# A change to a kernel

A Trainium2 kernel in raw Bass. Each change is traced through the code before it is run; then its result is given, and at the end why.

## The inputs

From the reference program:

~~~python
kernel_name = 'mk_lm_tower_d4_tok_ids1024_r4_df70fe'
~~~

The reference program's inputs, by name, type and shape:

~~~text
x: int32 [4, 512]
L0_tok_embeddings: float32 [8000, 256]
L0_attn_Wq: float32 [256, 256]
L0_attn_Wk: float32 [64, 256]
L0_attn_Wv: float32 [64, 256]
L0_attn_Wo: float32 [256, 256]
L0_attn_q_gamma: float32 [64]
L0_attn_k_gamma: float32 [64]
L0_ffn_norm1_w: float32 [256]
L0_ffn_w1: float32 [1024, 256]
L0_ffn_act_scale: float32 [1]
L0_ffn_act_bias: float32 [1]
L0_ffn_norm2_w: float32 [1024]
L0_ffn_w2: float32 [256, 1024]
L1_attn_Wq1: float32 [256, 256]
L1_attn_Wq2: float32 [256, 256]
L1_attn_Wk1: float32 [256, 256]
L1_attn_Wk2: float32 [256, 256]
L1_attn_Wv: float32 [256, 512]
L1_attn_Wc: float32 [512, 256]
L1_attn_lq1: float32 [16, 16]
L1_attn_lk1: float32 [16, 16]
L1_attn_lq2: float32 [16, 16]
L1_attn_lk2: float32 [16, 16]
L1_ffn_w_gate: float32 [768, 256]
L1_ffn_w_up: float32 [768, 256]
L1_ffn_w_down: float32 [256, 768]
L2_attn_Wq: float32 [256, 512]
L2_attn_Wkv: float32 [256, 1024]
L2_attn_Wo: float32 [512, 256]
L2_attn_bo: float32 [256]
L2_attn_rel_emb: float32 [32, 8]
L2_ffn_w_gate: float32 [704, 256]
L2_ffn_w_up: float32 [704, 256]
L2_ffn_w_down: float32 [256, 704]
L3_attn_Wq: float32 [256, 256]
L3_attn_bq: float32 [256]
L3_attn_Wk: float32 [256, 256]
L3_attn_bk: float32 [256]
L3_attn_Wv: float32 [256, 256]
L3_attn_bv: float32 [256]
L3_attn_Wo: float32 [256, 256]
L3_attn_bo: float32 [256]
L3_ffn_W_fc: float32 [1024, 256]
L3_ffn_ln_w: float32 [1024]
L3_ffn_ln_b: float32 [1024]
L3_ffn_W_proj: float32 [256, 1024]
~~~

## The kernel

This version passes the check below. Parts that the changes do not touch are left out, as marked.

~~~python
from contextlib import ExitStack
import numpy as np
import concourse.bass as bass
from concourse import mybir
F32 = mybir.dt.float32
BF16 = mybir.dt.bfloat16
I32 = mybir.dt.int32
ALU = mybir.AluOpType
ACT = mybir.ActivationFunctionType
AX = mybir.AxisListType
RMAX = bass.bass_isa.ReduceOp.max
RADD = bass.bass_isa.ReduceOp.add
P = 128
BATCH = 4
SEQ = 512
TOK = BATCH * SEQ
D = 256
KT = D // P
TPB = SEQ // P
NT = TOK // P
VOCAB = 8000
NEG = -1e30
MAGIC = 1.5 * 2.0 ** 23
LN_EPS = 1e-5
class Chain:
    def __init__(self, eng, sem, base=0):
        self.eng, self.sem, self.base, self.n = eng, sem, base, 0
    def __call__(self, ins):
        self.n += 1
        ins.then_inc(self.sem, 1)
        self.eng.wait_ge(self.sem, self.base + self.n)
class Space:
    def __init__(self, nc, stack, tag):
        self.nc, self.stack, self.tag = nc, stack, tag
    def sb(self, name, shape, dt=F32):
        return self.stack.enter_context(self.nc.sbuf_tensor(f"{self.tag}_{name}", shape, dt))
    def ps(self, name, shape, dt=F32):
        return self.stack.enter_context(self.nc.psum_tensor(f"{self.tag}_{name}", shape, dt))
    used = []
    def sem(self, name):
        sem = self.stack.enter_context(self.nc.semaphore(f"{self.tag}_{name}"))
        Space.used.append(sem.num)
        return sem
# ... lines 44 to 57 left out
def bcast(ap, axis, shape):
    return ap.unsqueeze(axis).to_broadcast(shape)
# ... lines 60 to 99 left out
        one = bass.ds(i, 1)
        return dve.tensor_scalar(out, h[:, one, :].rearrange("p a d -> p (a d)"), self.mean[:, one],
                                 self.rstd[:, one], ALU.subtract, ALU.mult)
def project_heads(nc, tag, h, ident, ones, v_all, q_dram, k_dram, w, kind):
    with ExitStack() as stack:
# ... lines 105 to 166 left out
        with nc.Block() as block:
# ... lines 168 to 181 left out
            def _(dve):
# ... lines 183 to 204 left out
                def norm_rotate(b):
                    c = Chain(dve, rot_chain, b * NORM_ROPE_STEPS)
                    dve.wait_ge(sq_ready, b + 1)
                    c(dve.tensor_reduce(ss[:], sq[:], AX.X, ALU.add))
# ... lines 209 to 212 left out
                    c(dve.tensor_tensor(raw[:], raw[:], bcast(rr[:], 3, [P, TPB, 5, 64]), ALU.mult))
                    c(dve.tensor_tensor(raw[:], raw[:], bcast(gamma[:], 1, [P, TPB, 5, 64]), ALU.mult))
                    x0, x1 = raw[:, :, :, 0:64:2], raw[:, :, :, 1:64:2]
                    cc = bcast(cos[:], 2, [P, TPB, 5, 32])
                    sn = bcast(sin[:], 2, [P, TPB, 5, 32])
# ... lines 218 to 228 left out
                def body(b, last):
# ... lines 230 to 242 left out
                    for f, (_, scale, _, rows, _) in enumerate(mats):
# ... lines 244 to 246 left out
                        dve.scalar_tensor_tensor(out=rest[0:rows, f % 2, :], in0=src,
                                                 scalar=scale,
# ... lines 249 to 259 left out
            def _(act):
# ... lines 261 to 273 left out
                def body(b, last):
# ... lines 275 to 292 left out
                    if rope:
                        for f, (_, scale, _, _, bs) in enumerate(mats):
# ... lines 295 to 307 left out
                    for f, (_, scale, _, rows, _) in enumerate(mats):
# ... lines 309 to 315 left out
                        act.activation(parts[0:rows, f % 4, 0, :], src, ACT.Copy,
                                       scale=scale).then_inc(high_ready, 1)
# ... lines 318 to 380 left out
def attend(nc, tag, h, ident, ident_bf, ones, masks, v_all, q_dram, k_dram, w, a):
# ... lines 382 to 387 left out
    QR, QC, KC = (P, 3, 2) if wide else (96, 1, 1)
    PAIRS = ((0, 0), (1, 0), (2, 1)) if wide else ((0, 0),)
    if a["window"]:
        key_tiles = [list(range(max(0, qb - 1), qb + 1)) for qb in range(TPB)]
    else:
        key_tiles = [list(range(0, qb + 1)) for qb in range(TPB)]
    QB = [TPB - 1 - j for j in range(TPB)]
    NK = [len(key_tiles[qb]) * P for qb in QB]
    OFF = [sum(NK[:j]) for j in range(TPB)]
    SEEN = [(kb * P, P * (1 + max(qb for qb in range(TPB) if kb in key_tiles[qb]))) for kb in range(TPB)]
    KU = 1 if shared else U
    BY_ACT = ((0, 1), (2,), (), ()) if biased else ((0,), (2,), (), ())
    BY_DVE = ((), (), (3,), ()) if biased else ((), (1,), (3,), ())
    with ExitStack() as stack:
        s = Space(nc, stack, tag)
        whole = a.get("whole", False)
        SLOTS = BATCH if whole else 1
        qs = s.sb("qs", [P, QC, SLOTS * U, SEQ], BF16)
        ks = s.sb("ks", [P, KC, SLOTS * KU, SEQ], BF16)
# ... lines 407 to 418 left out
        s_ps = s.ps("s_ps", [P, TPB, SEQ])
# ... lines 420 to 447 left out
        o_ready, v_ready, taken, backed = s.sem("o_ready"), s.sem("v_ready"), s.sem("taken"), s.sem("backed")
# ... lines 449 to 458 left out
        if wide:
            for c, (lo, hi) in enumerate(((0, 0), (1, 1), (0, 2))):
                q_moves += [(0, c, lo, 0), (64, c, hi, 0)]
            for c, (lo, hi) in enumerate(((0, 1), (2, 0))):
                k_moves += [(0, c, lo, 0), (64, c, hi, 0)]
# ... lines 464 to 467 left out
        def moves_of(dst, dram, moves, b, g, units):
            for row, c, x, m in moves:
                hs = units // maps
                at = (b if whole else 0) * (KU if dst is ks else U) + g * units
                to = dst[row:row + d, c, at + m:at + units:maps, :]
# ... lines 473 to 483 left out
        with nc.Block() as block:
            @block.sync
            def _(sp):
                def stacks(b, first):
                    for g in range(NG):
                        if not first:
                            sp.wait_ge(scored, (b - 1) * (U * TPB) + (g + 1) * UG * TPB)
                        if not shared:
                            for to, src in moves_of(ks, k_dram, k_moves, b, g, UG):
                                sp.dma_start(to, src).then_inc(q_in[g], 16)
                        for to, src in moves_of(qs, q_dram, q_moves, b, g, UG):
                            sp.dma_start(to, src).then_inc(q_in[g], 16)
                    if shared:
                        if not first:
                            sp.wait_ge(scored, b * (U * TPB))
                        for to, src in moves_of(ks, k_dram, k_moves, b, 0, 1):
                            sp.dma_start(to, src).then_inc(k_in, 16)
                stacks(0, True)
                if whole:
                    for b in range(1, BATCH):
                        for dst, dram, moves, n in ((ks, k_dram, k_moves, KU), (qs, q_dram, q_moves, U)):
# ... lines 505 to 509 left out
            def walk(eng, turn, arrive=None):
                groups = [(g * PG, (g + 1) * PG) for g in range(NG)] if arrive else [(0, U // 2)]
                def pairs(b, g, lo, hi):
# ... lines 513 to 517 left out
                    if hi - lo == 1:
                        halves(lo)
                    elif hi > lo:
                        with eng.Fori(lo, hi) as pair:
                            halves(pair)
                for g, (lo, hi) in enumerate(groups):
# ... lines 524 to 528 left out
                    pairs(0, g, lo + (g == 0), hi)
                with eng.Fori(1, BATCH) as b:
                    for g, (lo, hi) in enumerate(groups):
                        pairs(b, g, lo, hi)
                turn(BATCH, 0, 0, False, True, True)
                turn(BATCH, 0, 1, False, False, True)
            def turned_tiles(j):
                qb = QB[j]
                k0, n = key_tiles[qb][0], len(key_tiles[qb])
                return (pt[:, k0:k0 + n, qb * P:(qb + 1) * P],
# ... lines 539 to 552 left out
            def _(pe):
                def weigh(v, sub):
# ... lines 555 to 558 left out
                    for kb, (lo, hi) in enumerate(SEEN):
                        ins = pe.matmul(o_ps[0:dv + 1, 0, lo:hi], v_now[:, sub, kb, :], pt[:, kb, lo:hi],
                                        start=(kb == 0), stop=(kb == TPB - 1), skip_group_check=True)
                    ins.then_inc(weighed, 1)
                def turn_back(v):
# ... lines 564 to 566 left out
                    for qb in range(1, TPB):
                        ins = pe.transpose(o_ps[:, 1, qb * (dv + 1):(qb + 1) * (dv + 1)],
                                           o_t[:, qb * P:(qb + 1) * P], ident[0:dv + 1, 0:dv + 1])
                    ins.then_inc(backed, 1)
                def turn(b, pair, sub, score, work, late):
                    both = b * (U // 2) + pair
                    u = both * 2 + sub
                    if score:
                        at = both if whole else pair
                        one = bass.ds(at * 2 + sub, 1)
# ... lines 577 to 579 left out
                    for j, qb in enumerate(QB):
# ... lines 581 to 587 left out
                        if score:
                            out = s_ps[:, j, 0:NK[j]]
                            k0 = key_tiles[qb][0] * P
                            for n, (qc, kc) in enumerate(PAIRS):
                                lhs = qs[0:QR, qc, one, qb * P:(qb + 1) * P].rearrange("p a t -> p (a t)")
                                rhs = ks[0:QR, kc, kone, k0:k0 + NK[j]].rearrange("p a t -> p (a t)")
                                ins = pe.matmul(out, lhs, rhs, start=(n == 0), stop=(biased and n == len(PAIRS) - 1),
                                                skip_group_check=True)
                            if not biased:
                                if a["window"] and len(key_tiles[qb]) == 2:
                                    pe.matmul(out[:, 0:P], ident_bf[:], masks[:, 1, :], start=False, stop=False,
                                              skip_group_check=True)
                                ins = pe.matmul(out[:, NK[j] - P:NK[j]], ident_bf[:], masks[:, 0, :],
                                                start=False, stop=True, skip_group_check=True)
# ... lines 602 to 616 left out
                with pe.Fori(0, BATCH) as b:
                    def product(t):
                        pe.wait_ge(o_copied, b * TPB + t + 1)
                        pe.wait_ge(y_added, b * TPB)
                        if w.get("bo") is not None:
                            pe.matmul(s_ps[:, t, 0:D], ones[0:1, :], bo[:], start=True, stop=False)
                        for c in range(NCH):
                            ins = pe.matmul(s_ps[:, t, 0:D], ot[:, t % 2, c * P:(c + 1) * P], wo[:, c, :],
                                            start=(c == 0 and w.get("bo") is None), stop=(c == NCH - 1))
                        ins.then_inc(y_done, 1)
                    pe.wait_ge(o_ready, b + 1)
# ... lines 628 to 637 left out
            def _(act):
# ... lines 639 to 644 left out
                def turn(b, pair, sub, score, work, late):
# ... lines 646 to 651 left out
                    for j in range(TPB):
                        if work:
                            for step in BY_ACT[j]:
                                move(u - 1, step)
                        if score:
# ... lines 657 to 659 left out
                            src = summed[:, OFF[j]:OFF[j] + NK[j]] if biased else s_ps[:, j, 0:NK[j]]
# ... lines 661 to 674 left out
            def _(dve):
                CH = 2 if maps == 1 else 4
                def finish(both, sub):
# ... lines 678 to 685 left out
                    weight = bcast(inv[:, sub, :], 2, [P, TPB, dv])
# ... lines 687 to 697 left out
                def turn(b, pair, sub, score, work, late):
                    both = b * (U // 2) + pair
                    u = both * 2 + sub
                    for j in range(TPB):
                        if work:
                            for step in BY_DVE[j]:
                                move(u - 1, step)
                        if score:
                            src = s_ps[:, j, 0:NK[j]]
# ... lines 707 to 716 left out
                            dve.tensor_reduce(top[:, sub, j:j + 1], src, AX.X, ALU.max,
                                              negate=True).then_inc(maxed, 1)
                    if late:
                        finish(both - 1, sub)
                if maps == 2:
# ... lines 722 to 725 left out
                    dve.tensor_reduce(lam_sum[:], lam_prod[:], AX.X, ALU.add).then_inc(lam_ready, 1)
                    dve.wait_ge(lam_exped, 1)
                    c(dve.tensor_tensor(lam_once[:], lam_exp[:, 0, :], lam_exp[:, 1, :], ALU.subtract))
                    c(dve.tensor_scalar(lam[:], bcast(lam_once[:], 1, [P, BATCH, heads]), w["lambda_init"],
# ... lines 730 to 734 left out
                def stage(b):
# ... lines 736 to 738 left out
                    if maps == 2:
                        c = Chain(dve, g_chain, b * GROUP_STEPS + LAM_STEPS)
                        shape = [P, TPB * heads, dv]
                        dve.wait_ge(o_ready, b)
                        c(dve.tensor_reduce(g_mean[:], y, AX.X, ALU.add))
                        c(dve.tensor_scalar(g_mean[:], g_mean[:], 1.0 / dv, None, ALU.mult))
                        c(dve.tensor_tensor(y, y, bcast(g_mean[:], 2, shape), ALU.subtract))
                        c(dve.tensor_tensor(g_sq, y, y, ALU.mult))
                        c(dve.tensor_reduce(g_var[:], g_sq, AX.X, ALU.add))
# ... lines 748 to 753 left out
                        dve.tensor_tensor(dst, o[:, heads_of],
                                          bcast(g_mean[:].rearrange("p (h q) -> p h q", q=TPB), 3,
                                                [P, heads, TPB, dv]), ALU.mult).then_inc(o_ready, 1)
                        assert c.n == GROUP_STEPS, c.n
                    else:
                        dve.wait_ge(o_turned, b * TPB)
                        dve.tensor_copy(dst, o[:, heads_of]).then_inc(o_ready, 1)
                def add(b):
                    for t in range(TPB):
                        dve.wait_ge(y_done, b * TPB + t + 1)
                        row = h[:, bass.ds(b * TPB + t, 1), :].rearrange("p a d -> p (a d)")
                        dve.tensor_tensor(row, row, s_ps[:, t, 0:D], ALU.add).then_inc(y_added, 1)
# ... lines 766 to 770 left out
def attend_turned(nc, tag, h, ident, ident_bf, ones, masks, v_all, q_dram, k_dram, m_dram, w, a):
# ... lines 772 to 776 left out
    ROWS = 96
    GU, RING, LEAD = 8, a["ring"], 6
    GP = GU // 2
# ... lines 780 to 790 left out
    with ExitStack() as stack:
        s = Space(nc, stack, tag)
        qs = s.sb("qs", [P, RING, GU, SEQ], BF16)
        ks = s.sb("ks", [P, RING, GU, SEQ], BF16)
        pt = s.sb("pt", [P, NB, 2, WIDE])
        top = s.sb("top", [P, 2, GU * TPB])
        m_parts = s.sb("m_parts", [GU * TPB, 2, 2, P], BF16)
        o_t = s.sb("o_t", [P, SEQ])
        inv = s.sb("inv", [P, CU, TPB])
        o = s.sb("o", [P, BATCH * heads, TPB, dv])
        both = s.sb("both", [P, 2, TPB, dv])
# ... lines 802 to 807 stand in the diff
        if w.get("bo") is not None:
            bo = s.sb("bo", [1, D])
        if maps == 2:
            lam_less = s.sb("lam_less", [P, heads])
            lam_once = s.sb("lam_once", [P, heads])
            lam_in = s.sb("lam_in", [P, 4, heads, 16])
            lam_prod = s.sb("lam_prod", [P, 2, heads, 16])
# ... lines 815 to 821 left out
        stack_in = [s.sem(f"stack_in{r}") for r in range(RING)]
        m_in = [s.sem(f"m_in{r}") for r in range(RING)]
        ready, blank, ones_set = s.sem("loaded"), s.sem("blank"), s.sem("ones_set")
        scored, maxed, m_turned = s.sem("scored"), s.sem("maxed"), s.sem("m_turned")
        m_high, m_mid, m_out = s.sem("m_high"), s.sem("m_mid"), s.sem("m_out")
        st_done, exped, masked = s.sem("st_done"), s.sem("exped"), s.sem("masked")
# ... lines 828 to 834 stand in the diff
        if w.get("bo") is not None:
            loads.append((bo[:], w["bo"]))
        if maps == 2:
            for n, src in enumerate(w["lam"]):
                loads.append((lam_in[:, n].rearrange("p h e -> p (h e)"), src))
        def moves_of(dst, dram, order, g):
# ... lines 841 to 863 left out
        with nc.Block() as block:
            @block.sync
            def _(sp):
                def load(g):
                    if g >= RING:
                        sp.wait_ge(st_done, 6 * GP * (g - RING + 1))
                    for to, src in moves_of(ks, k_dram, K_PARTS, g):
                        sp.dma_start(to, src).then_inc(stack_in[g % RING], 16)
                    for to, src in moves_of(qs, q_dram, Q_PARTS, g):
                        sp.dma_start(to, src).then_inc(stack_in[g % RING], 16)
                def maxima(g):
                    at = m_dram[:, g, :]
                    sp.wait_ge(m_high, g + 1)
                    sp.wait_ge(m_mid, g + 1)
                    sp.dma_start(at.rearrange("x (r q) -> r x q", q=P), m_parts[:, g % 2]).then_inc(m_out, 16)
                    sp.wait_ge(m_out, 16 * (g + 1))
                    sp.dma_start(qs[ROWS:ROWS + 2, g % RING], at.rearrange("x (u t) -> x u t", t=SEQ)).then_inc(
                        m_in[g % RING], 16)
                for g in range(RING):
                    load(g)
                for g in range(NG):
                    maxima(g)
                    if g >= 1 and g - 1 + RING < NG:
# ... lines 887 to 892 stand in the diff
                    for half, diagonal in enumerate((slice(0, 5, 4), slice(7, 10, 2))):
                        for u in range(2):
                            tiles = row[:, u, diagonal, :]
                            pool.wait_ge(exped, 6 * p + 3 + 2 * half + u)
                            pool.affine_select(out=tiles, in_=tiles, compare_op=ALU.is_ge, fill=0.0, base=0,
                                               pattern=[[0, 2], [1, P]], channel_multiplier=-1).then_inc(masked, 1)
            @block.tensor
            def _(pe):
                def score(t, step):
                    n, g, pl = 3 * t + step, t // GP, t % GP
                    slot = n % 2 * 2
                    if step == 0 and pl == 0:
                        pe.wait_ge(stack_in[g % RING], 16 * PER_GROUP * (g // RING + 1))
                    if n >= 2:
                        pe.wait_ge(maxed, n - 1)
                    if step == 0 and pl == 1 and g >= 1:
                        pe.wait_ge(m_mid, g)
                    tiles = ((2, 0, 384),), ((1, 0, 256), (0, 256, 384)), ((3, 0, 512),)
# ... lines 911 to 924 stand in the diff
                    pe.wait_ge(maxed, 3 * GP * (g + 1))
                    slot = (3 * t + 1) % 2 * 2
                    pe.transpose(s_ps[0:GU * TPB, slot, 384:512], top[:, g % 2, :], ident[:]).then_inc(m_turned, 1)
                def turned_scores(p, i):
                    n, g = 6 * p + i, p // GP
                    at = g % RING, 2 * (p % GP) + i % 2
                    if i == 0 and p == 0:
# ... lines 932 to 936 left out
                    for kb in ((0,), (1,), (2, 3))[i // 2]:
                        lo = 256 if kb == 3 else 0
                        ins = pe.matmul(st_ps[:, n % 2, lo:lo + (TPB - kb) * P],
                                        ks[0:ROWS + 2, at[0], at[1], kb * P:(kb + 1) * P],
                                        qs[0:ROWS + 2, at[0], at[1], kb * P:SEQ], start=(kb < 3), stop=True,
                                        skip_group_check=True)
                    ins.then_inc(st_done, 1)
                def weigh(c, kb):
# ... lines 945 to 951 left out
                    for n in range(CU):
                        p = CL * c + n // 2
                        b, head = p // PB, p % PB * 2 // maps + (n % 2 if maps == 1 else 0)
                        ins = pe.matmul(o_ps[n * STRIP:n * STRIP + E, c % 2, kb * P:SEQ],
                                        v_all[:, b * TPB + kb, head, :],
                                        pt[:, p % NB, n % 2, OFF[kb]:OFF[kb] + (TPB - kb) * P],
                                        start=(kb == 0), stop=(kb == TPB - 1), skip_group_check=True)
                    if kb == TPB - 1:
                        ins.then_inc(weighed, 1)
                def turn_back(c):
                    pe.wait_ge(taken, c + 1)
                    for qb in range(TPB):
                        ins = pe.transpose(o_ps[:, c % 2, qb * P:qb * P + HIGH], o_t[0:HIGH, qb * P:(qb + 1) * P],
# ... lines 965 to 996 left out
                with pe.Fori(0, BATCH) as b:
                    def product(t):
                        pe.wait_ge(o_copied, b * TPB + t + 1)
                        pe.wait_ge(y_added, b * TPB)
                        if w.get("bo") is not None:
                            pe.matmul(s_ps[:, t, 0:D], ones[0:1, :], bo[:], start=True, stop=False)
                        for c in range(NCH):
                            ins = pe.matmul(s_ps[:, t, 0:D], ot[:, t % 2, c * P:(c + 1) * P], wo[:, c, :],
                                            start=(c == 0 and w.get("bo") is None), stop=(c == NCH - 1))
                        ins.then_inc(y_done, 1)
                    pe.wait_ge(o_ready, b + 1)
# ... lines 1008 to 1017 left out
            def _(act):
# ... lines 1019 to 1023 left out
                def exponent(p, i):
# ... lines 1025 to 1028 left out
                    lo, hi = ((0, 512), (512, 896), (896, 1280))[i // 2]
                    act.activation(pt[:, p % NB, i % 2, lo:hi], st_ps[:, n % 2, 0:hi - lo], ACT.Exp).then_inc(exped, 1)
# ... lines 1031 to 1048 left out
                with act.Fori(0, BATCH) as b:
                    if maps == 2:
                        act.wait_ge(var_ready, b + 1)
                        act.activation(g_std[:], g_var[:], ACT.Sqrt).then_inc(std_ready, 1)
                    for t in range(TPB):
                        act.wait_ge(o_turned, b * TPB + t + 1)
                        act.activation(ot[:, t % 2, :], st_ps[:, t % 2, 0:HD], ACT.Copy).then_inc(o_copied, 1)
# ... lines 1056 to 1061 stand in the diff
                    for m in range(2):
                        c(dve.tensor_tensor(lam_prod[:, m], lam_in[:, 2 * m], lam_in[:, 2 * m + 1], ALU.mult))
                    dve.tensor_reduce(lam_sum[:], lam_prod[:], AX.X, ALU.add).then_inc(lam_ready, 1)
                    dve.wait_ge(lam_exped, 1)
                    c(dve.tensor_tensor(lam_once[:], lam_exp[:, 1, :], lam_exp[:, 0, :], ALU.subtract))
                    c(dve.tensor_scalar(lam_less[:], lam_once[:], -w["lambda_init"], None, ALU.add))
                    LAM_STEPS, GROUP_STEPS = c.n, 7
                def maximum(t, step):
                    n, g, pl = 3 * t + step, t // GP, t % GP
                    slot = n % 2 * 2
                    if step == 0 and pl == 0 and g >= 2:
                        dve.wait_ge(m_turned, g - 1)
# ... lines 1074 to 1081 stand in the diff
                    turned = s_ps[0:GU * TPB, (3 * t + 1) % 2 * 2, 384:512]
                    dve.wait_ge(m_turned, g + 1)
                    if g >= 2:
                        dve.wait_ge(m_out, 16 * (g - 1))
                    dve.tensor_copy(m_parts[:, g % 2, 0, :], turned).then_inc(m_high, 1)
                    dve.wait_ge(m_high, g + 1)
                    dve.tensor_tensor(m_parts[:, g % 2, 1, :], turned,
                                      m_parts[:, g % 2, 0, :], ALU.subtract).then_inc(m_mid, 1)
                def finish(c):
# ... lines 1091 to 1096 left out
                    weight = bcast(inv[:], 3, [P, CU, TPB, dv])
# ... lines 1098 to 1122 left out
                def stage(b):
# ... lines 1124 to 1126 left out
                    if maps == 2:
                        c = Chain(dve, g_chain, b * GROUP_STEPS + LAM_STEPS)
                        shape = [P, TPB * heads, dv]
                        dve.wait_ge(o_ready, b)
                        c(dve.tensor_reduce(g_mean[:], y, AX.X, ALU.add))
                        c(dve.tensor_scalar(g_mean[:], g_mean[:], 1.0 / dv, None, ALU.mult))
                        c(dve.tensor_tensor(y, y, bcast(g_mean[:], 2, shape), ALU.subtract))
                        c(dve.tensor_tensor(g_sq, y, y, ALU.mult))
                        c(dve.tensor_reduce(g_var[:], g_sq, AX.X, ALU.add))
# ... lines 1136 to 1141 left out
                        dve.tensor_tensor(dst, o[:, heads_of],
                                          bcast(g_mean[:].rearrange("p (h q) -> p h q", q=TPB), 3,
                                                [P, heads, TPB, dv]), ALU.mult).then_inc(o_ready, 1)
                        assert c.n == GROUP_STEPS, c.n
                    else:
                        dve.wait_ge(o_turned, b * TPB)
                        dve.tensor_copy(dst, o[:, heads_of]).then_inc(o_ready, 1)
                def add(b):
                    for t in range(TPB):
                        dve.wait_ge(y_done, b * TPB + t + 1)
                        row = h[:, bass.ds(b * TPB + t, 1), :].rearrange("p a d -> p (a d)")
                        dve.tensor_tensor(row, row, s_ps[:, t, 0:D], ALU.add).then_inc(y_added, 1)
# ... lines 1154 to 1158 left out
def attend_wide(nc, tag, h, ident, ones, v_all, q_dram, k_dram, table, w, a):
# ... lines 1160 to 1163 left out
    RING = a["ring"]
# ... lines 1165 to 1167 left out
    KU = 1 if shared else 2
    PAIRS = ((0, 0), (1, 0), (2, 1))
    LARGE = 3e38
    keys = [list(range(max(0, qb - 1) if window else 0, qb + 1)) for qb in range(TPB)]
    NK = [len(k) * P for k in keys]
    rows = [[qb for qb in range(TPB) if kb in keys[qb]] for kb in range(TPB)]
# ... lines 1174 to 1177 left out
    OFF = [sum(NK[:qb]) for qb in range(TPB)]
    AT = [P * sum(len(r) for r in rows[:kb]) for kb in range(TPB)]
    WIDE = sum(NK)
    SPAN = table.shape[2]
    with ExitStack() as stack:
        s = Space(nc, stack, tag)
        qs = s.sb("qs", [P, 3, RING, 2, SEQ], BF16)
        ks = s.sb("ks", [P, 2, RING, KU, SEQ], BF16)
# ... lines 1186 to 1194 left out
        s_ps = s.ps("s_ps", [P, 3, SEQ])
# ... lines 1196 to 1210 left out
        def moves_of(p):
            b, first, r = p // PB, p % PB * 2, p % RING
            here = slice(b * SEQ, (b + 1) * SEQ)
            for c, parts in enumerate(((0, 1), (2, 0))):
                for half, x in enumerate(parts):
                    lo = 0 if shared else first * d
                    yield ks[half * d:(half + 1) * d, c, r], k_dram[x, lo:lo + KU * d, here].rearrange(
                        "(h e) t -> e h t", e=d)
            for c, parts in enumerate(((0, 0), (1, 1), (0, 2))):
                for half, x in enumerate(parts):
                    yield qs[half * d:(half + 1) * d, c, r], q_dram[x, first * d:(first + 2) * d, here].rearrange(
# ... lines 1222 to 1226 left out
        with nc.Block() as block:
# ... lines 1228 to 1235 left out
            def _(pool):
                if window:
                    pool.memset(table[:], 0.0).then_inc(masked, 1)
                    pool.wait_ge(masked, 1)
                    pool.affine_select(out=table[:, 0, :], in_=table[:, 0, :], compare_op=ALU.is_ge, fill=NEG, base=0,
                                       pattern=[[1, SPAN]], channel_multiplier=-1).then_inc(masked, 1)
                    pool.wait_ge(masked, 2)
                    pool.affine_select(out=table[:, 0, :], in_=table[:, 0, :], compare_op=ALU.is_ge, fill=NEG, base=P,
                                       pattern=[[-1, SPAN]], channel_multiplier=1).then_inc(masked, 1)
            @block.tensor
            def _(pe):
                def score(p, k):
# ... lines 1248 to 1252 left out
                    at = 0
                    for qb in STEPS[k % NS]:
                        for j, (qc, kc) in enumerate(PAIRS):
                            ins = pe.matmul(s_ps[:, n % 3, at:at + NK[qb]], qs[:, qc, p % RING, u, qb * P:(qb + 1) * P],
                                            ks[:, kc, p % RING, u % KU, keys[qb][0] * P:keys[qb][0] * P + NK[qb]],
                                            start=(j == 0 and at == 0), stop=(j == 2), skip_group_check=True)
                        at += NK[qb]
                    ins.then_inc(scored, 1)
                def turn(p, k):
# ... lines 1262 to 1266 left out
                    at = 0
                    for kb in GROUPS[k % NS]:
                        for qb in rows[kb]:
                            lo = OFF[qb] + (kb - keys[qb][0]) * P
                            ins = pe.transpose(t_ps[:, n % 2, at:at + P], probs[:, (2 * p + u) % 4, lo:lo + P],
                                               ident[:])
                            at += P
                    ins.then_inc(turned, 1)
                def weigh(p, kb):
# ... lines 1276 to 1280 left out
                    for u in range(2):
                        head = 0 if shared else p % PB * 2 + u
                        n = len(rows[kb]) * P
                        ins = pe.matmul(o_ps[u * dv:(u + 1) * dv, p % 2, rows[kb][0] * P:rows[kb][0] * P + n],
                                        v_all[:, p // PB * TPB + kb, head, 0:dv], pt[:, p % 2, u, AT[kb]:AT[kb] + n],
                                        start=(kb == 0), stop=(kb == TPB - 1), skip_group_check=True)
                    if kb == TPB - 1:
                        ins.then_inc(weighed, 1)
                def turn_back(p):
                    pe.wait_ge(taken, p + 1)
                    for qb in range(TPB):
                        ins = pe.transpose(o_ps[:, p % 2, qb * P:(qb + 1) * P], o_t[:, qb * P:(qb + 1) * P], ident[:])
# ... lines 1293 to 1330 left out
            def _(act):
                for to, src in loads:
                    act.dma_start(to, src).then_inc(ready, 16)
                def exponent(p, k):
# ... lines 1335 to 1338 left out
                    for qb in STEPS[k % NS]:
                        row = probs[:, (2 * p + u) % 4, OFF[qb]:OFF[qb] + NK[qb]]
                        act.activation(row, row, ACT.Exp, bias=top[:, p % 2, u, qb:qb + 1], scale=-1.0,
                                       accum_out=sums[:, p % 4, u, qb:qb + 1]).then_inc(exped, 1)
# ... lines 1343 to 1374 left out
            def _(dve):
                def add(p, k):
# ... lines 1377 to 1384 left out
                    at = 0
                    for qb in STEPS[k % NS]:
                        head = 0 if table.shape[1] == 1 else p % PB * 2 + u
                        ins = dve.tensor_tensor_reduce(
                            out=probs[:, (2 * p + u) % 4, OFF[qb]:OFF[qb] + NK[qb]], in0=s_ps[:, n % 3, at:at + NK[qb]],
                            in1=table[:, head, SPAN - NK[qb]:SPAN], scale=-1.0, scalar=LARGE, op0=ALU.add, op1=ALU.min,
                            accum_out=top[:, p % 2, u, qb:qb + 1])
                        at += NK[qb]
# ... lines 1393 to 1402 left out
                def finish(p):
# ... lines 1404 to 1412 left out
                    dve.tensor_tensor(
                        o[:, b % 2, :, p % PB * P:(p % PB + 1) * P].rearrange("p q (u e) -> p q u e", u=2),
                        o_ps[:, p % 2, :].rearrange("p (q u e) -> p q u e", q=TPB, u=2),
                        bcast(inv[:].rearrange("p u q -> p q u"), 3, [P, TPB, 2, dv]), ALU.mult).then_inc(finished, 1)
# ... lines 1417 to 1431 left out
def to_ternary(eng, c, wf, scale, out):
    c(eng.tensor_scalar(wf, wf, scale, MAGIC, ALU.mult, ALU.add))
    c(eng.tensor_scalar(wf, wf, -MAGIC, 1.0, ALU.add, ALU.min))
    return eng.tensor_scalar(out, wf, -1.0, None, ALU.max)
def ffn0(nc, h, ident_bf, a):
    H = 1024
    HT = H // P
    with ExitStack() as stack:
# ... lines 1440 to 1472 left out
        with nc.Block() as block:
# ... lines 1474 to 1485 left out
            def _(dve):
# ... lines 1487 to 1495 left out
                for n, wf in enumerate((w1f, w2f)):
                    dve.tensor_reduce(sums[:, n:n + 1], wf[:], AX.XY, ALU.add,
# ... lines 1498 to 1509 left out
                def front(i):
# ... lines 1511 to 1514 left out
                    c(dve.tensor_reduce(top[:, 0:1], xn[:], AX.X, ALU.max, apply_absolute_value=True))
# ... lines 1516 to 1523 left out
                def middle(i, late):
# ... lines 1525 to 1529 left out
                    c(dve.tensor_reduce(top[:, 1:2], weighed[:], AX.X, ALU.max, apply_absolute_value=True))
# ... lines 1531 to 1555 left out
            def _(act):
# ... lines 1557 to 1563 left out
                def activate(i):
# ... lines 1565 to 1567 left out
                    act.activation(hidden[:], f_ps[:], ACT.Relu, scale=relu_scale[:]).then_inc(relu_ready, 1)
# ... lines 1569 to 1574 left out
                    act.activation(act_h[:], sq[:], ACT.Identity, bias=affine[:, 1:2],
                                   scale=affine[:, 0:1]).then_inc(act_ready, 1)
                def mean_square(i):
# ... lines 1578 to 1580 left out
                    act.activation(squares[:], act_h[:], ACT.Square, accum_out=hss[:]).then_inc(ss_ready, 1)
# ... lines 1582 to 1597 left out
            def _(pe):
                def turn(i, first, mid, late):
                    if late:
                        pe.wait_ge(hq_ready, i - 1)
                        pe.wait_ge(ht_ready, i - 2)
                        for k in range(HT):
                            ins = pe.transpose(h_ps[:, k * P:(k + 1) * P], hq[:, k * P:(k + 1) * P], ident_bf[:])
                        ins.then_inc(h_turned, 1)
                    if first:
                        pe.wait_ge(xq_ready, i + 1)
                        pe.wait_ge(xt_ready, i)
                        for k in range(KT):
                            ins = pe.transpose(x_ps[:, k * P:(k + 1) * P], xq[:, k * P:(k + 1) * P], ident_bf[:])
# ... lines 1611 to 1630 left out
def ffn1(nc, h, ident, a):
    HID = 768
# ... lines 1633 to 1636 left out
    with ExitStack() as stack:
# ... lines 1638 to 1652 left out
        scale, inv = s.sb("scale", [P, 5]), s.sb("inv", [P, 5])
# ... lines 1654 to 1659 left out
        gate_cut, sig_ready, o_ready, y_done, added, up_cut = (s.sem("gate_cut"), s.sem("sig_ready"),
                                                               s.sem("o_ready"), s.sem("y_done"), s.sem("added"),
# ... lines 1662 to 1667 left out
        X, UP, GATE, GATED, O = range(5)
        with nc.Block() as block:
# ... lines 1670 to 1674 left out
            def _(pool):
                pool.memset(magic[:], MAGIC).then_inc(magic_set, 1)
                for n, (lo, hi) in enumerate(((X, X + 1), (UP, GATE + 1), (GATED, GATED + 1), (O, O + 1))):
                    pool.wait_ge(topped, n + 1)
                    pool.partition_all_reduce(alltop[:, lo:hi], top[:, lo:hi], P, RMAX).then_inc(alltopped, 1)
# ... lines 1680 to 1694 left out
            def _(dve):
                norm.statistics(dve, h)
                c = Chain(dve, chain)
                def scales(lo, hi, n):
                    dve.wait_ge(alltopped, n + 1)
                    c(dve.tensor_scalar(scale[:, lo:hi], alltop[:, lo:hi], 1.0 / 32767, 1e-12, ALU.mult, ALU.max))
                    dve.reciprocal(inv[:, lo:hi], scale[:, lo:hi]).then_inc(scaled, 1)
# ... lines 1702 to 1705 left out
                dve.tensor_reduce(top[:, X:X + 1], flat, AX.X, ALU.max, apply_absolute_value=True).then_inc(topped, 1)
                w = Chain(dve, w_chain)
                dve.wait_ge(ready, 16 * NW)
                for n in range(NW):
# ... lines 1710 to 1717 left out
                    dve.tensor_tensor(v, v, bcast(wtop[:], 2, shape), ALU.mult).then_inc(w_cut, 1)
# ... lines 1719 to 1732 left out
                dve.tensor_reduce(top[:, GATE:GATE + 1], tops[:, 0, :], AX.X, ALU.max).then_inc(topped, 1)
# ... lines 1734 to 1749 left out
                dve.tensor_reduce(top[:, GATED:GATED + 1], tops2[:, 0, :], AX.X, ALU.max).then_inc(topped, 1)
# ... lines 1751 to 1762 left out
                dve.tensor_reduce(top[:, O:O + 1], tops2[:, 1, :], AX.X, ALU.max).then_inc(topped, 1)
                scales(O, O + 1, 3)
                for b in range(BATCH + 1):
                    if b < BATCH:
                        cut = cut_o[b % 2]
                        dve.wait_ge(o_scaled, b + 1)
                        dve.tensor_scalar(cut, cut, -MAGIC, scale[:, O:O + 1], ALU.add, ALU.mult).then_inc(o_ready, 1)
# ... lines 1770 to 1776 left out
            def _(act):
# ... lines 1778 to 1783 left out
                with act.Fori(0, BATCH) as b:
# ... lines 1785 to 1787 left out
                    for f in range(F):
                        act.wait_ge(done, b * F + f + 1)
                        act.activation((gate if f < IT else up)[:, f % IT, bass.ds(b * SEQ, SEQ)], f_ps[:, f % 4, :],
                                       ACT.Copy, scale=scale[:, X:X + 1]).then_inc(copied, 1)
                def scale_gate(it, at):
                    act.activation(gate[:, it, :], gate[:, it, :], ACT.Identity, bias=magic[:],
                                   scale=inv[:, at:at + 1]).then_inc(gate_scaled, 1)
                act.wait_ge(magic_set, 1)
                act.wait_ge(scaled, 2)
                for it in range(IT + 1):
                    if it < IT:
                        scale_gate(it, GATE)
                    if it >= 1:
# ... lines 1801 to 1806 left out
                        act.activation(sg, sg, ACT.Identity, bias=magic[:], scale=65536.0).then_inc(sig_ready, 1)
# ... lines 1808 to 1811 left out
                for b in range(BATCH):
                    if b >= 2:
                        act.wait_ge(y_done, TPB * (b - 1))
                    act.activation(cut_o[b % 2], gate[:, :, b * SEQ:(b + 1) * SEQ], ACT.Identity, bias=magic[:],
                                   scale=inv[:, O:O + 1]).then_inc(o_scaled, 1)
            @block.tensor
            def _(pe):
# ... lines 1819 to 1848 left out
                for b in range(BATCH):
                    pe.wait_ge(o_ready, b + 1)
# ... lines 1851 to 1863 left out
    c(dve.tensor_reduce(top, v, AX.X, ALU.max, apply_absolute_value=True))
# ... lines 1865 to 1873 left out
def ffn2(nc, h, ident, a):
    HID = 704
# ... lines 1876 to 1878 left out
    with ExitStack() as stack:
# ... lines 1880 to 1885 left out
        both = s.sb("both", [P, 2, HID + D])
# ... lines 1887 to 1907 left out
        with nc.Block() as block:
# ... lines 1909 to 1921 left out
            def _(dve):
# ... lines 1923 to 1933 left out
                for i in range(NT + 4):
# ... lines 1935 to 1948 left out
                    if i < NT + 2:
                        if i < NT:
                            dve.wait_ge(xn_ready, i + 1)
                        lo, hi = 0 if i >= 2 else HID, HID + D if i < NT else HID
# ... lines 1953 to 1958 left out
            def _(act):
                norm.root(act)
                def normalise(i):
                    if i >= 2:
                        act.wait_ge(x_turned, i - 1)
                    act.activation(both[:, i % 2, HID:HID + D], h[:, i, :], ACT.Identity, bias=less[:, i:i + 1],
                                   scale=norm.rstd[:, i:i + 1]).then_inc(xn_ready, 1)
# ... lines 1966 to 2040 left out
def ffn3(nc, h, ident, a):
    H = 1024
    HT = H // P
    with ExitStack() as stack:
# ... lines 2045 to 2068 left out
        with nc.Block() as block:
# ... lines 2070 to 2130 left out
            def _(act):
# ... lines 2132 to 2143 left out
                def weigh(i):
                    act.wait_ge(h_turned, 2 * i + 1)
                    for k in range(4):
                        act.activation(ht[:, k, :], h_ps[:, 0, k * P:(k + 1) * P], ACT.Identity,
                                       bias=ln[:, 1, k:k + 1], scale=ln[:, 0, k:k + 1]).then_inc(ht_act, 1)
# ... lines 2149 to 2196 left out
def embed(nc, h, ident, ident_bf, ones, masks, gathered, ids, table):
    with ExitStack() as stack:
# ... lines 2199 to 2206 left out
        with nc.Block() as block:
# ... lines 2208 to 2225 left out
            def _(pool):
                pool.memset(ident[:], 0.0).then_inc(zeroed, 1)
                pool.memset(masks[:], 0.0).then_inc(zeroed, 1)
                pool.wait_ge(zeroed, 2)
                pool.affine_select(out=ident[:], in_=ident[:], compare_op=ALU.not_equal, fill=1.0, base=0,
                                   pattern=[[-1, P]], channel_multiplier=1).then_inc(zeroed, 1)
                pool.affine_select(out=masks[:, 0, :], in_=masks[:, 0, :], compare_op=ALU.is_ge, fill=NEG, base=0,
                                   pattern=[[-1, P]], channel_multiplier=1)
                pool.affine_select(out=masks[:, 1, :], in_=masks[:, 1, :], compare_op=ALU.is_ge, fill=NEG, base=0,
                                   pattern=[[1, P]], channel_multiplier=-1).then_inc(zeroed, 1)
# ... lines 2236 to 2240 left out
def program(nc, a, out):
    Space.used.clear()
    with ExitStack() as stack:
        h = stack.enter_context(nc.sbuf_tensor("h", [P, NT, D], F32))
        ident = stack.enter_context(nc.sbuf_tensor("ident", [P, P], F32))
        ident_bf = stack.enter_context(nc.sbuf_tensor("ident_bf", [P, P], BF16))
        ones = stack.enter_context(nc.sbuf_tensor("ones", [P, P], F32))
        masks = stack.enter_context(nc.sbuf_tensor("masks", [P, 2, P], BF16))
# ... lines 2249 to 2253 left out
        def attention(tag, kind, heads_v, dv, q, k, w1, w2, cfg):
            with ExitStack() as st:
# ... lines 2256 to 2260 left out
                elif cfg.get("pairs_together"):
                    groups = BATCH * cfg["units"] // 8
                    m_dram = nc.dram_tensor(tag + "_m", (2, groups, 8 * SEQ), BF16, kind="Internal").ap()
# ... lines 2264 to 2268 left out
        with nc.sbuf_tensor("window_mask", [P, 1, 2 * P], F32) as mask:
# ... lines 2270 to 2287 left out
        with nc.sbuf_tensor("bias_table", [P, 8, SEQ], F32) as table:
# ... lines 2289 to 2307 left out
def relative_bias(nc, rel_emb, onehot, bias_dram, table):
    HEADS = 8
    with ExitStack() as stack:
# ... lines 2311 to 2320 left out
        with nc.Block() as block:
# ... lines 2322 to 2331 left out
            def _(pool):
                pool.memset(flip[:], 0.0).then_inc(flip_made, 1)
                pool.wait_ge(flip_made, 1)
                pool.affine_select(out=flip[:], in_=flip[:], compare_op=ALU.not_equal, fill=1.0, base=1 - P,
                                   pattern=[[1, P]], channel_multiplier=1).then_inc(flip_made, 1)
# ... lines 2337 to 2347 left out
            def _(dve):
                dve.memset(rows[:, SEQ:BIAS_LEN], NEG).then_inc(copied, 1)
# ... lines 2350 to 2428 left out
~~~

## The check

Each version is built for the chip and then run in the instruction-level simulator with its race detector on. The run must end, and the outputs must be finite and agree with the reference within bounds. A version can fail by a data race, a semaphore race, a deadlock, NaN or inf, wrong values, a read of memory that it has not written, or a refusal by the build. The simulator fills memory that was never written with NaN and refuses most reads of bytes that still belong to an earlier tile.

## Change 1, to the kernel above

~~~diff
--- before.py
+++ after.py
@@ -802,6 +802,7 @@
         o_now = s.sb("o_now", [P, TPB, heads * dv])
         ot = s.sb("ot", [P, 2, HD])
         wo = s.sb("wo", [P, NCH, D])
+        causal = s.sb("causal", [P, SEQ])
         s_ps = s.ps("s_ps", [P, 4, SEQ])
         st_ps = s.ps("st_ps", [P, 2, SEQ])
         o_ps = s.ps("o_ps", [P, 2, SEQ])
@@ -828,7 +829,7 @@
         weighed, taken, backed = s.sem("weighed"), s.sem("taken"), s.sem("backed")
         finished, chain = s.sem("finished"), s.sem("chain")
         o_turned, o_copied, y_done, y_added = s.sem("o_turned"), s.sem("o_copied"), s.sem("y_done"), s.sem("y_added")
-        o_ready = s.sem("o_ready")
+        o_ready, table_set = s.sem("o_ready"), s.sem("table_set")
         lam_ready, lam_exped, var_ready, std_ready, g_chain = (
             s.sem("lam_ready"), s.sem("lam_exped"), s.sem("var_ready"), s.sem("std_ready"), s.sem("g_chain"))
         loads = [(wo[:], w["wo"])]
@@ -887,6 +888,11 @@
                         load(g - 1 + RING)
             @block.gpsimd
             def _(pool):
+                pool.memset(causal[:], 0.0).then_inc(table_set, 1)
+                pool.wait_ge(table_set, 1)
+                pool.affine_select(out=causal[:, SEQ - P:SEQ], in_=causal[:, SEQ - P:SEQ], compare_op=ALU.is_ge, fill=NEG,
+                                   base=0, pattern=[[-1, P]], channel_multiplier=1).then_inc(table_set, 1)
+                pool.wait_ge(table_set, 2)
                 pool.memset(ks[ROWS:ROWS + 2], 1.0).then_inc(ones_set, 1)
                 for p in range(NP):
                     row = pt[:, p % NB].rearrange("p u (k q) -> p u k q", q=P)
@@ -911,14 +917,9 @@
                     for u in range(2):
                         at = g % RING, 2 * pl + u
                         for k, (qb, lo, hi) in enumerate(tiles[step]):
-                            pe.matmul(s_ps[:, slot + u, lo:hi], qs[0:ROWS, at[0], at[1], qb * P:(qb + 1) * P],
-                                      ks[0:ROWS, at[0], at[1], 0:hi - lo], start=(k == 0), stop=False,
-                                      skip_group_check=True)
-                    for u in range(2):
-                        lo, hi = ((256, 384), (128, 384), (384, 512))[step]
-                        ins = pe.matmul(s_ps[:, slot + u, lo:hi].rearrange("p (a q) -> p a q", q=P), ident_bf[:],
-                                        bcast(masks[:, 0, :], 1, [P, (hi - lo) // P, P]), start=False, stop=True,
-                                        skip_group_check=True)
+                            ins = pe.matmul(s_ps[:, slot + u, lo:hi], qs[0:ROWS, at[0], at[1], qb * P:(qb + 1) * P],
+                                            ks[0:ROWS, at[0], at[1], 0:hi - lo], start=(k == 0), stop=True,
+                                            skip_group_check=True)
                     ins.then_inc(scored, 1)
                 def turn_maxima(t):
                     g = t // GP - 1
@@ -1056,6 +1057,7 @@
             @block.vector
             def _(dve):
                 dve.memset(o_ps[:], 0.0).then_inc(blank, 1)
+                dve.wait_ge(table_set, 2)
                 if maps == 2:
                     dve.wait_ge(ready, 16 * len(loads))
                     c = Chain(dve, g_chain)
@@ -1074,8 +1076,11 @@
                     dve.wait_ge(scored, n + 1)
                     col = top[:, g % 2, :].rearrange("p (u q) -> p u q", q=TPB)[:, 2 * pl:2 * pl + 2, :]
                     for qb, lo, hi in (((2, 0, 384),), ((1, 0, 256), (0, 256, 384)), ((3, 0, 512),))[step]:
-                        ins = dve.tensor_reduce(col[:, :, qb], s_ps[:, slot:slot + 2, lo:hi], AX.X, ALU.max,
-                                                negate=True)
+                        for u in range(2):
+                            ins = dve.tensor_tensor_reduce(
+                                out=s_ps[:, slot + u, lo:hi], in0=s_ps[:, slot + u, lo:hi],
+                                in1=causal[:, SEQ - (hi - lo):SEQ], scale=-1.0, scalar=3e38, op0=ALU.add, op1=ALU.min,
+                                accum_out=col[:, u, qb:qb + 1])
                     ins.then_inc(maxed, 1)
                 def split_maxima(t):
                     g = t // GP - 1
~~~

### Trace

**Step 1. Hunks.**
- Hunk 1: adds SBUF `causal` [P, 512] fp32, 2048 bytes per partition.
- Hunk 2: adds semaphore `table_set`.
- Hunk 3: GpSimd memsets `causal`, selects its columns 384:512, and waits on `table_set` 1 and 2, all before `ones_set`.
- Hunk 4: drops the `ident_bf` x `masks` matmuls into `s_ps`. The score matmul becomes `stop=True` and its `ins` carries `scored`.
- Hunk 5: DVE waits for `table_set` 2 after the `o_ps` memset.
- Hunk 6: replaces each `tensor_reduce` over two banks by two `tensor_tensor_reduce`, in place in `s_ps`, with `accum_out` in `top`.

**Step 2. Space and the new semaphore.** Does `causal` fit? `h` takes 16384 bytes, and `qs` and `ks` take 8192 bytes each per `RING` slot. `pt` takes 10240 per `NB` slot. `RING` comes from the configuration and `NB` is in left-out lines, so the total cannot be formed. Growth is 2 KiB. This stays an open but small risk. PSUM stays at 4 + 2 + 2 = 8 banks. One more semaphore sits beside roughly forty named ones.

**Step 3. Building the table.** The memset makes `table_set` 1, and `pool.wait_ge(table_set, 1)` orders it before the in-place select. The select raises it to 2. DVE waits for exactly 2, and only these two increments exist, chained by the wait, so no other increment can satisfy either wait. All 512 columns are written before DVE reads any. GpSimd touches only SBUF here.

Could the extra waits lock up? GpSimd waits only on its own instructions, then reaches the `ones_set` memset. DVE waits after its `blank` increment and depends on nothing from PE. Both proceed.

**Step 4. Mask contents.** The select keeps where `p - q >= 0` and fills -1e30 elsewhere. That is the same `pattern=[[-1, P]]`, `channel_multiplier=1` as `masks[:, 0, :]` in `embed`. Queries lie on partitions because `qs` is the stationary operand.
- Step 0, qb 2, 0:384: `causal[:, 128:512]`. Its last 128 columns meet s columns 256:384, the old masked range.
- Step 1, qb 1, 0:256: `causal[:, 256:512]`, diagonal on 128:256. Then qb 0, 256:384: `causal[:, 384:512]`, diagonal on 256:384. The old range was 128:384.
- Step 2, qb 3, 0:512: the whole table, diagonal on 384:512.

Every old mask range is reproduced, and the other columns receive 0.

**Step 5. Sign and reduction.** Is the accumulated value the same quantity as `negate=True` gave? In `attend_wide` the same form, scale -1.0 with add and min, writes `probs`, and ACT then does `Exp` with `scale=-1.0` and `bias=top`. This is exp(s - max) only if out = -(s + table) and accum = min(out) = -max. With that meaning, here `top` = -max of the masked row. Masked entries become about +1e30, far above the negated real scores, so min ignores them. The diagonal itself is kept in every row, so every minimum is a real score.

Does anything still need the positive scores in `s_ps`? `turned_scores` recomputes them from `ks` and `qs` into `st_ps`. The printed readers of `s_ps` after this are the transposed maxima and the final products, which rewrite their regions. The sign change in PSUM is harmless.

**Step 6. Accumulation bits after losing the last matmul.** For step 1, in bank `slot + u`, k=0 starts and writes 0:256, clearing the bank's bits. Then k=1 with `start=False` writes 256:384, where the bits are clear, and overwrites. The Trainium skill's PSUM page states this for a bank whose first matmul alone has the first flag. The second output therefore holds plain scores even though DVE left old negated values there. Steps 0 and 2 have one matmul each with `start=True`. `u` picks different banks, so no start clears an unfinished group. Each DVE read of lo:hi equals a range just written.

`ins` is now assigned in the inner loop, and its last value is u=1, last k. PE matmuls complete in order, so one `scored` increment covers both banks.

**Step 7. Slots by hand.** n=0 uses banks 0,1; n=1 uses 2,3; n=2 uses 0,1 after `maxed` 1. DVE handles n=0 after `scored` 1 and increments `maxed` on its last instruction, so PE's start on n=2 follows the in-place writes of n=0. For a middle n=7: banks 2,3, `maxed` >= 6, hence n=0..5 are finished, including n=5 on the same banks. The last n has the same distance of two. In step 1 DVE issues four instructions, with only the fourth incrementing. The DVE queue is strict FIFO and each later instruction follows the flush of the earlier ones, so the final increment covers the earlier writes. One increment per n is preserved, so `maxed` totals such as `3 * GP * (g + 1)` still agree.

**Step 8. Collision with the transposed maxima.** These live in bank `(3t+1)%2*2`, columns 384:512. Do the new DVE writes destroy them? Step 1 on that bank writes 0:384. A later step 0 on that parity also stops at 384. Step 2 on that parity, at n = 3t+5, covers 0:512, but PE reaches t+1 only past `pe.wait_ge(m_mid, g)`, so `split_maxima` has consumed the values. The call order around `turn_maxima` is left out. DVE's bank footprint and its release point are those of the former reads, so the edit opens no longer window on a bank; PE's own writes there are fewer.

**Step 9. Operand rules.** `in0` and `out` are one identical fp32 PSUM access of [128, n], within one bank. `in1` is SBUF, so only one tensor input is in PSUM and the two-SBUF-input hang rule does not apply. The PSUM write is 4-byte. In-place elementwise use has no shifted overlap, and a PSUM operand excludes the two-port mode. `accum_out` is `col[:, u, qb:qb + 1]`, [128, 1]. For pl=1, u=1, qb=2 it is column 3*4+2 = 14 of `top`, the same column as before. All 32 columns per group get written: four qb, two u, GP=4 pairs. Reuse of a `top` half still sits behind `m_turned, g - 1`, and the transposing PE waits for `maxed`.

No two successive DVE instructions depend on each other: ranges, banks and `top` columns are distinct, and `causal` is only read.

**Step 10. Weighing.** No certain fault emerges. The riskiest new access is the in-place DVE write to `s_ps`; it is closed against PE by `pe.wait_ge(maxed, n - 1)` and against stale accumulation by `start=(k == 0)`. The residual doubts are the unformed SBUF total with 2 KiB added, and the hidden call order near the transpose. The forecast is that the version should pass.

Verdict before the run: it passes the check (chance of passing: 85 in 100).

### Result

The version passed the check. It also gave the right result on a Trainium2 chip.

## Why change 1 passed

A near version failed with a data race:

~~~text
RaceCondition: Serialization hazard (Pool instruction with Q7 core 6 writing SBUF partitions 96-111 then Pool instruction with Q7 core 0 writing SBUF partitions 96-111): the earlier instruction is Pool instruction #37 and engine Pool is only synchronized with Pool instructions through #36 when the current instruction issues; two Q7 cores both reading, or both writing, the same 16 SBUF partitions at the same time can corrupt data and hang the Pool engine (seen on trn2 hardware). Make the Pool engine wait for the earlier instruction's completion before it issues the current one.
Earlier instruction:
[cut]
~~~

From that version to this one:

~~~diff
--- before.py
+++ after.py
@@ -893,4 +893,5 @@
                 pool.affine_select(out=causal[:, SEQ - P:SEQ], in_=causal[:, SEQ - P:SEQ], compare_op=ALU.is_ge, fill=NEG,
                                    base=0, pattern=[[-1, P]], channel_multiplier=1).then_inc(table_set, 1)
+                pool.wait_ge(table_set, 2)
                 pool.memset(ks[ROWS:ROWS + 2], 1.0).then_inc(ones_set, 1)
                 for p in range(NP):
~~~

The place where this edit could most easily break is on the Pool queue, where a full-height select is followed by a two-row memset. The select on `causal[:, SEQ - P:SEQ]` starts at partition 0, so Q7 core 6 writes partitions 96-111. The next compute instruction is `pool.memset(ks[ROWS:ROWS + 2], 1.0)` with `ROWS = 96`. Cores are counted from the operand's start partition, so core 0 serves 96-111. The operands are different tensors, but two cores write in one 16-partition group.

The second `pool.wait_ge(table_set, 2)` holds the memset until the select has completed. The near version lacks exactly that line. Its message names core 6, then core 0, both on 96-111, with Pool synchronized only through #36. The pair is likely the select as #37 and the `ks` memset; the later instruction's text is cut. DVE's own wait for 2 does not hold Pool.

The deciding rule comes from the message. The GPSIMD page supports it in part: a completion does not hold back the next Pool instruction. Before the change no full-height select stood ahead of that memset in this block. The in-place `s_ps` writes are held by `pe.wait_ge(maxed, n - 1)`.

The trace in hindsight. The forecast was right, but the line the near version proves essential was never given its reason. Step 3 treats the second wait only as a possible lock-up: "GpSimd waits only on its own instructions". That is true, yet it leaves out that select and memset use cores 6 and 0 on partitions 96-111.

Step 7 is false in "each later instruction follows the flush of the earlier ones": the VectorE page says a next op that is not held starts earlier. Strict FIFO was the other ground given.

Recounted and sound: 10240 bytes per `NB` slot, column 14, 32 columns, `maxed` >= 6 at n=7, and n = 3t+5.

The pass settles step 2's space doubt. Step 8 rested on left-out call order, and no race was reported there.

To carry over. When a full-height Pool instruction is put ahead of one whose operand starts at another partition, count the Q7 cores from each start; if two cores meet on the same 16 partitions, look for a Pool wait on the first's completion, even when the tensors differ.
